# A change to a kernel

A Trainium2 kernel in raw Bass. Each change is traced through the code before it is run; then its result is given, and at the end why.

## The inputs

From the reference program:

~~~python
kernel_name = 'mk_flamingo_gated_d2_seqx_r8_9a86ac'
~~~

The reference program's inputs, by name, type and shape:

~~~text
x: float32 [4, 256, 256]
ctx_512: float32 [4, 256, 64]
g_xattn: float32 [2]
g_ffn: float32 [2]
L0_xattn_W0: float32 [8, 64, 32]
L0_xattn_a_self0: float32 [8, 32]
L0_xattn_a_neigh0: float32 [8, 32]
L0_xattn_b0: float32 [8, 32]
L0_xattn_W1: float32 [8, 256, 32]
L0_xattn_a_self1: float32 [8, 32]
L0_xattn_a_neigh1: float32 [8, 32]
L0_xattn_b1: float32 [8, 32]
L0_ffn_gate_w: float32 [704, 256]
L0_ffn_up_w: float32 [704, 256]
L0_ffn_down_w: float32 [256, 704]
L0_ffn_gate_s: float32 [704]
L0_ffn_up_s: float32 [704]
L0_ffn_down_s: float32 [256]
L1_xattn_Wq: float32 [64, 64]
L1_xattn_Wk: float32 [64, 64]
L1_xattn_gamma_raw: float32 []
L1_ffn_gate_w: float32 [8, 256]
L1_ffn_w1: float32 [8, 512, 256]
L1_ffn_w2: float32 [8, 256, 512]
L1_ffn_w3: float32 [8, 512, 256]
~~~

## The kernel

This version passes the check below. Parts that the changes do not touch are left out, as marked.

~~~python
from contextlib import ExitStack
import concourse.bass as bass
from concourse import mybir
F32, I32, U32, BF16 = mybir.dt.float32, mybir.dt.int32, mybir.dt.uint32, mybir.dt.bfloat16
ALU = mybir.AluOpType
ACT = mybir.ActivationFunctionType
AX = mybir.AxisListType
P = 128
B, N, C = 4, 256, 256
T = B * N // P
D = 64
H, FO = 8, 32
# ... lines 13 to 15 left out
FULL = INTER // P
TAIL = INTER - FULL * P
E, F = 8, 512
TOPK = max(1, int(N * 0.3))
ROUNDS = -(-TOPK // 8)
GUESS, AIM, SLOPES = 0.524, TOPK - 9, (100.0, 140.0)
HUGE = 2.0 ** 100
# ... lines 23 to 32 stand in the diff
EPS = 1e-5
BIG = 1e10
# ... lines 35 to 42 left out
def build(nc, x_in, ctx2_in, g_xattn, g_ffn, gamma, w0_in, w0T_in, b0_in, w1_in, w1T_in, a_in, b1_in,
          gw_in, uw_in, dw_in, gs_in, us_in, ds_in, wq_in, wk_in, rg_in, e1_in, e3_in, e2_in,
          out, force_general=False):
    xn3_dram = nc.dram_tensor("xn3_rows", [B * N, C], F32, kind="Internal").ap()
    f_dram = [nc.dram_tensor(f"graph_rows{b}", [N, C], F32, kind="Internal").ap() for b in range(B)]
    ctx = ExitStack()
    with ctx:
        def sb(name, shape, dt=F32):
            return ctx.enter_context(nc.sbuf_tensor(name, shape, dt))
        def sem(name):
            return ctx.enter_context(nc.semaphore(name))
        PS = ctx.enter_context(nc.psum_tensor("PS", [P, 8, 512], F32))
        ident = sb("ident", [P, P])
        ident16 = sb("ident16", [P, P], BF16)
        ones = sb("ones", [P, P])
        before = sb("before", [P, P])
        ones16 = sb("ones16", [P, P], BF16)
        before16 = sb("before16", [P, P], BF16)
# ... lines 61 to 70 stand in the diff
        node16 = sb("node16", [P, 2], BF16)
        x = sb("x", [P, T, C])
# ... lines 73 to 85 left out
        e1 = sb("e1", [P, E * 1024])
        e3 = sb("e3", [P, E * 1024])
        e2 = sb("e2", [P, E * 1024])
# ... lines 89 to 123 left out
        work = sb("work", [P, 2, N])
# ... lines 125 to 180 left out
        spare = sb("spare", [P, E])
        left = sb("left", [P, E])
# ... lines 183 to 197 stand in the diff
        sli = sb("sli", [P, 2 * T], I32)
        sji = sb("sji", [P, 2 * T], I32)
        spi = sb("spi", [P, 2 * T], I32)
# ... lines 201 to 203 left out
        RB = sb("RB", [P, 6, 2 * T, NL], BF16)
        PA = h0T[:, 0, 0:4 * P].bitcast(BF16).rearrange("p (t n) -> p t n", t=2 * HT)
        PB = h0T[:, 1, :].bitcast(BF16).rearrange("p (t n) -> p t n", t=2 * T)
        ids = [sb("ids_early", [P, E], U32), sb("ids_late", [P, NL], U32)]
        rest_ids = [sb("rest_early", [P, E]), sb("rest_late", [P, NL])]
# ... lines 209 to 214 stand in the diff
        hhT = [hT[:, 2 + q, :] for q in range(2)]
        xgT = [hT[:, 5, q * C:(q + 1) * C].rearrange("p (k n) -> p k n", k=2) for q in range(2)]
# ... lines 217 to 233 left out
        consts = sem("consts")
# ... lines 235 to 239 left out
        pool_passed = sem("pool_passed")
# ... lines 241 to 308 left out
        eoff_ready = sem("eoff_ready")
        blocks_ready = sem("blocks_ready")
        list_done = sem("list_done")
# ... lines 312 to 317 stand in the diff
        up1_done = sem("up1_done")
        up3_done = sem("up3_done")
        silu_ready = sem("silu_ready")
        gated = sem("gated")
        hhT_done = sem("hhT_done")
        hhT_copied = sem("hhT_copied")
        y_done = sem("y_done")
        y_scaled = sem("y_scaled")
        sidx_set = sem("sidx_set")
        scattered = sem("scattered")
# ... lines 328 to 335 left out
        TURN_BANK = (6, 7, 5, 7)
        KEPT_BANK = 6
        COUNT_BANK = (0, 5)
        LIST_AT = ((2, 0), (6, C), (7, 0), (5, 0))
        Y_BANK = 6
# ... lines 341 to 370 left out
        DVE_ORDER = [("split_bias", 0), ("hidden_elu", 0), ("hidden_elu", 1), ("top", 0), ("hot", 0), ("feat_elu", 0, 0), ("feat_elu", 0, 1),
# ... lines 372 to 383 left out
                     ("ids", 0), ("odds", 0), ("ffn_down", 2),
                     ("attn_stats", 2), ("ffn_down", 3), ("attn_stats", 3), ("attn_scale", 2), ("keep", 1),
                     ("attn_scale", 3), ("gate", 0), ("attn", 1), ("attn_out", 2), ("moe_stats", 2),
# ... lines 387 to 393 stand in the diff
                      ("gather", 0), ("gather", 1), ("gather", 2), ("gather", 3), ("attn_stats", 2), ("attn_stats", 3),
# ... lines 395 to 401 stand in the diff
        HEAD_STEPS = 12
        PRE_STEPS, MID_STEPS, POST_STEPS = 8, 7, 6
# ... lines 404 to 418 stand in the diff
            xv = x_in.rearrange("(t p) c -> p t c", p=P)
            sp.dma_start(ctx2[:, 0:N], ctx2_in[:, 0:N]).then_inc(ctx_loaded[0], 16)
            sp.dma_start(w0x[:, 0:H * FO], w0_in).then_inc(w0_loaded, 16)
            sp.dma_start(w1x[:, :, 0:H * FO], w1_in.rearrange("(k p) n -> p k n", p=P)).then_inc(w1_loaded, 16)
            sp.dma_start(x[:, 0:HT, :], xv[:, 0:HT, :]).then_inc(x_loaded[0], 16)
            sp.dma_start(ctx2[:, N:2 * N], ctx2_in[:, N:2 * N]).then_inc(ctx_loaded[1], 16)
            sp.dma_start(gates[:, 0:2], rows(g_xattn)).then_inc(gates_loaded, 16)
            sp.dma_start(gates[:, 2:4], rows(g_ffn)).then_inc(gates_loaded, 16)
            sp.dma_start(gates[:, 4:5], rows(gamma)).then_inc(gates_loaded, 16)
            sp.dma_start(x[:, HT:T, :], xv[:, HT:T, :]).then_inc(x_loaded[1], 16)
            def load_up(w, src):
                sp.dma_start(w[:, :, :], src.rearrange("(k p) n -> p k n", p=P)).then_inc(ffn_loaded, 16)
# ... lines 431 to 433 left out
            def load_weights(e, pieces):
                for w, src in pieces:
                    sp.dma_start(w[:, e * 1024:(e + 1) * 1024], src[e]).then_inc(experts_loaded[e], 16)
# ... lines 437 to 460 left out
            for p, (t, n) in enumerate(PARTS):
                if p == 2:
                    sp.wait_ge(ffn_u_done, 2 * FULL)
                    sp.wait_ge(ffn_g_done, 2 * IT)
                    for e in (5, 6):
                        load_weights(e, ((e1, e1_in), (e3, e3_in)))
                    sp.wait_ge(down_done, len(PARTS))
                    for e in (5, 6):
                        load_weights(e, ((e2, e2_in),))
                sp.wait_ge(x3_ready, p + 1)
                sp.dma_start(out.rearrange("(t p) c -> p t c", p=P)[:, t:t + n, :],
                             xr[:, t:t + n, :]).then_inc(out_stored[p], 16)
                sp.wait_ge(xn_ready, XT["turn_moe", p] + 1)
                sp.dma_start(xn3_dram.rearrange("(t p) c -> p t c", p=P)[:, t:t + n, :],
                             xn[:, t % HT:t % HT + n, :]).then_inc(rows_stored[p], 16)
# ... lines 476 to 481 stand in the diff
            def own(ins):
                done[0] += 1
                ins.then_inc(pool_done, 1)
                pool.wait_ge(pool_done, done[0])
            pool.memset(ones[:, :], 1.0).then_inc(ones_ready, 1)
            pool.memset(b1_rows[:, 0, :], 0.0).then_inc(b1_row_zero, 1)
            pool.iota(later_part[:, 1:2], [[0, 1]], base=0, channel_multiplier=1, allow_small_or_imprecise_dtypes=True).then_inc(b1_row_zero, 1)
            pool.memset(nhalf[:, :], -0.5).then_inc(consts, 1)
            pool.memset(one8[:, :], 1.0).then_inc(consts, 1)
            own(pool.memset(ident[:, :], 0.0))
            pool.affine_select(out=ident[:, :], in_=ident[:, :], compare_op=ALU.not_equal, fill=1.0,
                               base=0, pattern=[[-1, P]], channel_multiplier=1).then_inc(consts, 1)
            own(pool.memset(before[:, :], 1.0))
            pool.affine_select(out=before[:, :], in_=before[:, :], compare_op=ALU.is_gt, fill=0.0,
                               base=0, pattern=[[1, P]], channel_multiplier=-1).then_inc(consts, 1)
            pool.memset(ones16_bias[:, :], 1.0).then_inc(consts, 1)
# ... lines 498 to 509 stand in the diff
                pool.iota(token[:, 0, h * 2 * HT:(h + 1) * 2 * HT], [[0, 2], [P, HT]], base=h * HT * P - PAD,
                          channel_multiplier=0, **small).then_inc(consts, 1)
            pool.iota(token[:, 1, :], [[0, 2 * T]], base=0, channel_multiplier=1, **small).then_inc(consts, 1)
            pool.memset(dw[0:P - TAIL, FULL, :], 0.0).then_inc(consts, 1)
            pool.memset(hT[0:P - TAIL, FULL, :], 0.0).then_inc(consts, 1)
            pool.wait_ge(consts, 4)
            pool.tensor_copy(ident16[:, :], ident[:, :]).then_inc(consts, 1)
            pool.tensor_copy(before16[:, :], before[:, :]).then_inc(consts, 1)
            pool.memset(half_power[:, :], 0.5).then_inc(consts, 1)
            pool.memset(norms[:, :, :], 0.0).then_inc(consts, 1)
            own(pool.iota(node[:, :], [[P, 2]], base=0, channel_multiplier=1, **small))
            pool.tensor_copy(node16[:, :], node[:, :]).then_inc(consts, 1)
            pool.wait_ge(consts, CONSTS)
            bound = pool.to_reg(B * N - 1)
# ... lines 524 to 531 left out
            def spread(h):
                cols = slice(h * HT, (h + 1) * HT)
# ... lines 534 to 540 left out
            def gather_rows(b):
                pool.wait_ge(index_ready, b // 2 + 1)
                pool.wait_ge(feat_stored[b], 16)
                for t in range(2 * b, 2 * b + 2):
                    pool.sem_inc(pool_passed)
                    pool.indirect_dma_start(
                        out=picked[:, t, :], out_offset=None, in_=f_dram[b],
                        in_offset=bass.IndirectOffsetOnAxis(ap=gix[:, t:t + 1], axis=0),
                        bounds_check=last_node, oob_is_err=False).then_inc(row_picked[t], 16)
# ... lines 550 to 552 left out
            def gather(j):
                h, at = place(j)
                if j % E == 0:
                    pool.wait_ge(list_ready, h + 1)
                    wait_rows(h)
                if j in (0, HT):
                    pool.wait_ge(a2_ready, HT + j)
                if j >= E:
                    pool.wait_ge(xgT_done, j - E + 1)
                pool.sem_inc(pool_passed)
                pool.indirect_dma_start(
                    out=xg[j % E], out_offset=None, in_=xn3_dram[0:(HN, B * N)[h], :],
                    in_offset=bass.IndirectOffsetOnAxis(ap=ids[h][:, at:at + 1], axis=0),
                    bounds_check=(half_bound, bound)[h], oob_is_err=False).then_inc(gathered[j % E], 16)
            def scatter(j):
                h, at = place(j)
                if j == 0:
                    pool.wait_ge(out_stored[0], 16)
                    pool.wait_ge(out_stored[1], 16)
# ... lines 572 to 602 stand in the diff
                    deviations(name, *at)
                elif name == "hidden_low":
# ... lines 605 to 607 left out
                elif name == "gather_rows":
                    gather_rows(*at)
                elif name == "gather":
# ... lines 611 to 634 stand in the diff
            act.dma_start(b0[:, :], b0_in).then_inc(b0_loaded, 16)
            act.wait_ge(b1_row_zero, 2)
            act.dma_start(b1_rows[0:3, 0, :], b1_in.rearrange("h f -> (h f)").rearrange("(a n) -> a n", a=1).to_broadcast([3, C])).then_inc(b1_row_loaded, 16)
# ... lines 638 to 644 left out
            def mix_in(h):
                act.wait_ge(qk_done, 1)
                act.activation(mix, PS[:, 2, 0:D], copy).then_inc(qk_copied, 1)
# ... lines 648 to 652 left out
            def sims(h):
                for q in range(2 * h, 2 * h + 2):
                    act.wait_ge(sim_done, q + 1)
                    act.activation(sim[:, 2 * q:2 * q + 2, :],
                                   PS[:, SIM_BANK[q], :].rearrange("p (a n) -> p a n", a=2),
                                   copy, scale=1.0 / 16.0).then_inc(sim_copied, 1)
# ... lines 659 to 781 left out
            def copy_x_over(j, q):
                act.wait_ge(xgT_done, j + 1)
                act.activation(xgT[q], PS[:, 4, q * 256:(q + 1) * 256].rearrange("p (k n) -> p k n", k=2),
                               copy).then_inc(xgT_copied, 1)
            def copy_x(j):
                if j >= 2:
                    act.wait_ge(up3_done, j - 1)
                copy_x_over(j, j % 2)
            def silu_over(j, q):
                act.wait_ge(up1_done, j + 1)
                act.activation(th[:, q, :], PS[:, q, :], ACT.Silu).then_inc(silu_ready, 1)
            def silu(j):
                if j >= 2:
                    act.wait_ge(gated, j - 1)
                silu_over(j, j % 2)
            def copy_hhT(o, q):
                act.wait_ge(hhT_done, o + 1)
                act.activation(hhT[q], PS[:, 5, :], copy).then_inc(hhT_copied, 1)
            def scale_y(j):
                h, at = place(j)
# ... lines 802 to 815 stand in the diff
                         gates=gates_in, graph_check=graph_check, turn_ffn=turn_ffn, ffn_up=ffn_up, turn_moe=turn_moe)
# ... lines 817 to 841 stand in the diff
            def own(ins):
                done[0] += 1
                ins.then_inc(dve_done, 1)
                dve.wait_ge(dve_done, done[0])
            def mark(ins):
                done[0] += 1
                ins.then_inc(dve_done, 1)
                return done[0]
            def after(n):
                dve.wait_ge(dve_done, n)
# ... lines 852 to 1048 left out
            def index(h):
                cols = slice(h * HT, (h + 1) * HT)
                dve.wait_ge(composed, h + 1)
                dve.tensor_scalar(gix[:, cols], PS[:, HOT_BANK[h], 8:8 + HT], float(N - 1), None, ALU.min).then_inc(index_ready, 1)
# ... lines 1053 to 1263 left out
            def shares(h):
# ... lines 1265 to 1289 left out
                else:
                    for n in range(3):
                        for g in range(2):
                            cols = slice(g * 2 * HT, (g + 1) * 2 * HT)
# ... lines 1294 to 1296 left out
            def tokens(h):
                if h == 0:
                    for n in range(2):
# ... lines 1300 to 1306 stand in the diff
                                                token[:, n, :].unsqueeze(2).to_broadcast([P, 2 * T, NL]), ALU.mult)
                ins.then_inc(rh_ready, 1)
            def places(to, at, n):
# ... lines 1310 to 1324 left out
            def spare_slots(h):
# ... lines 1326 to 1331 left out
                own(dve.tensor_tensor(column[:, 0], slot[:, 0], iota_c[:, :].unsqueeze(2).to_broadcast([P, E, HT]), ALU.add))
            def ranks_late():
                read_tally(1)
# ... lines 1335 to 1346 stand in the diff
                                                   in1=base[:, :].unsqueeze(2).to_broadcast([P, E, HT]),
                                                   op0=ALU.is_ge, op1=ALU.mult)
# ... lines 1349 to 1366 left out
            def take_ids(h):
                n = (E, NL)[h]
                bank, col = LIST_AT[2 * h]
# ... lines 1370 to 1375 stand in the diff
                bank, col = LIST_AT[2 * h + 1]
                got = PS[:, bank, col:col + 3 * n]
                dve.wait_ge(list_done, 2 * h + 2)
                own(dve.tensor_copy(coef[h][:, :], got[:, 0:n]))
# ... lines 1380 to 1391 stand in the diff
                dve.tensor_tensor(hh[me], th[:, me, :], PS[:, 2 + me, :], ALU.mult).then_inc(gated, 1)
            def gate(j):
                if j >= 2:
                    dve.wait_ge(y_done, j - 1)
# ... lines 1396 to 1402 stand in the diff
            for stage in DVE_ORDER:
                name, *at = stage
# ... lines 1405 to 1417 stand in the diff
                for _ in range(n):
                    pe.matmul(PS[:, bank, 0:P], ones[:, :], ones[:, :], start=True, stop=True)
            def stay_warm(n, bank):
# ... lines 1421 to 1633 left out
            def count(h):
# ... lines 1635 to 1639 left out
                to = PS[:, COUNT_BANK[h], 0:E * (HT + 1)].rearrange("p (e t) -> p e t", e=E)
# ... lines 1641 to 1644 left out
            def block_list(v):
# ... lines 1646 to 1648 left out
                bank, col = LIST_AT[v]
# ... lines 1650 to 1655 left out
                for n in range(n_tokens):
                    if n % 4 == 0 and what == 0:
                        pe.wait_ge(ph_ready, (2 * h) + n // 4 + 1)
                    mm = pe.matmul(PS[:, bank, col:col + n_cols * n_blocks].rearrange("p (a b) -> p a b", a=n_cols),
                                   at[:, n, :], R[:, first:first + n_cols, n, :], start=(n == 0), stop=(n == n_tokens - 1))
                mm.then_inc(list_done, 1)
# ... lines 1662 to 1679 stand in the diff
                        mm = pe.matmul(PS[:, bank + q, f * P:(f + 1) * P], w[:, k * F + f * P:k * F + (f + 1) * P],
                                       xgT[q][:, k, :], start=(k == 0), stop=(k == 1))
                mm.then_inc(ready, 1)
            def up1(j):
                pe.wait_ge(xgT_copied, j + 1)
                if j >= 2:
                    pe.wait_ge(gated, j - 1)
                e = expert_of(j)
                if j < E:
                    pe.wait_ge(experts_loaded[e], 16 * 3)
                up(W1[e], 0, j % 2, up1_done)
            def up3(j):
                up(W3[expert_of(j)], 2, j % 2, up3_done)
            def down(j):
                q = j % 2
                pe.wait_ge(gated, j + 1)
                if j == 0:
                    pe.wait_ge(x3_ready, 3)
                if j >= 1:
                    pe.wait_ge(y_scaled, j)
                for f in range(F // P):
# ... lines 1701 to 1725 stand in the diff
                         turn_moe=turn_moe, router=router)
            pe.wait_ge(ones_ready, 1)
            open_clock_gate(WARM_UP, 7)
# ... lines 1729 to 1765 stand in the diff
    import concourse.bacc as bacc
# ... lines 1767 to 1769 left out
    def columns(v, at):
        last = np.zeros(P, v.dtype)
# ... lines 1772 to 1779 left out
    def expert(w, k):
        e, n, kp = w.shape
        return w.reshape(e, n, k, P).transpose(0, 3, 2, 1).reshape(e, P, k * n)
# ... lines 1783 to 1807 left out
~~~

## The check

Each version is built for the chip and then run in the instruction-level simulator with its race detector on. The run must end, and the outputs must be finite and agree with the reference within bounds. A version can fail by a data race, a semaphore race, a deadlock, NaN or inf, wrong values, a read of memory that it has not written, or a refusal by the build. The simulator fills memory that was never written with NaN and refuses most reads of bytes that still belong to an earlier tile.

## Change 1, to the kernel above

~~~diff
--- before.py
+++ after.py
@@ -23,10 +23,13 @@
 SLOTS = 2 * B * N
 EARLY = (0, 1, 2, 3, 4, 7, 5, 6)
 LATE = (1, 2, 3, 4, 5, 6, 7, 0)
-STATIC = 2 * E - 1
-OVER = 14
-NO = OVER + 2
+PACKS = (E + 5, E + 6)
+STATIC = 2 * E + len(PACKS)
+HALF = P // 2
+NH = 24
+NO = NH // 2
 NL = E + NO
+MOST = 6 * 2
 PAD = 4096
 HT = T // 2
 HN = HT * P
@@ -61,10 +64,11 @@
         ones16_bias = sb("ones16_bias", [P, P], BF16)
         iota_p = sb("iota_p", [P, P])
         iota_e = sb("iota_e", [P, E])
-        iota_q = sb("iota_q", [P, E])
+        iota_h = sb("iota_h", [P, MOST])
+        later_half = sb("later_half", [P, 1])
         iota_c = sb("iota_c", [P, E])
         iota_w = sb("iota_w", [P, E])
-        iota_b = sb("iota_b", [P, NL])
+        iota_b = sb("iota_b", [P, NH])
         token = sb("token", [P, 2, 2 * T])
         nhalf = sb("nhalf", [P, HT])
         node = sb("node", [P, 2])
@@ -183,15 +187,16 @@
         slot = sb("slot", [P, 2, E, HT])
         early = sb("early", [P, E, HT])
         column = sb("column", [P, 2, E, HT])
-        nb = sb("nb", [P, E, E - 2])
+        nb = sb("nb", [P, E, MOST])
         nblk = sb("nblk", [P, E])
         incl = sb("incl", [P, E])
         base = sb("base", [P, E])
         one8 = sb("one8", [P, E])
         ecmp = sb("ecmp", [P, 16, E])
         which = ecmp[:, :, :].rearrange("p a b -> p (a b)").rearrange("p (t n) -> p t n", t=T)
-        eblk = sb("eblk", [P, NO])
-        eoff = sb("eoff", [P, NO], I32)
+        ehalf = sb("ehalf", [P, NH, E])
+        eblk = sb("eblk", [P, NH])
+        eoff = sb("eoff", [P, NH], I32)
         blocks = sb("blocks", [P, 2], I32)
         past = sb("past", [P, 2, E, HT])
         slf = sb("slf", [P, 2 * T])
@@ -209,6 +214,11 @@
         coef = [sb("coef_early", [P, E]), sb("coef_late", [P, NL])]
         gidx = [sb(f"gidx{q}", [P, 1], U32) for q in range(2)]
         sidx = [sb(f"sidx{q}", [P, 1], U32) for q in range(2)]
+        pack_row = sb("pack_row", [P, 2])
+        pack_ids = sb("pack_ids", [P, 2], U32)
+        twice = sb("twice", [P, 2])
+        same = [work[:, p, :] for p in range(2)]
+        raw = [z[0][:, p * C:(p + 1) * C] for p in range(2)]
         xg = [sim[:, s, :] for s in range(E)]
         yv = [a2[:, s, :] for s in range(E)]
         hh = [hT[:, q, :] for q in range(2)]
@@ -312,6 +322,14 @@
         list_ready = sem("list_ready")
         coef_ready = sem("coef_ready")
         gidx_set = sem("gidx_set")
+        row_numbers = sem("row_numbers")
+        rows_spread = sem("rows_spread")
+        same_ready = sem("same_ready")
+        staged = [sem(f"staged{p}") for p in range(2)]
+        staged_more = sem("staged_more")
+        gathered_more = sem("gathered_more")
+        merge_done = sem("merge_done")
+        merged = sem("merged")
         gathered = [sem(f"gathered{s}") for s in range(E)]
         xgT_done = sem("xgT_done")
         xgT_copied = sem("xgT_copied")
@@ -387,7 +405,7 @@
                      ("attn_out", 3), ("moe_stats", 3), ("norm_moe", 2), ("spare", 0), ("norm_moe", 3), ("shares", 0), ("gate", 1),
                      ("choices", 2), ("coefs", 0), ("choices", 3), ("gate", 2),
                      ("onehots", 1), ("gate", 3), ("odds", 1), ("ranks", 1), ("gate", 4), ("tokens", 1), ("ids", 1), ("experts", 0),
-                     ("gate", 5), ("shares", 1), ("gate", 6), ("coefs", 1)]
+                     ("gate", 5), ("shares", 1), ("gate", 6), ("coefs", 1), ("gate", 7), ("same", 0)]
         POOL_ORDER = [("hidden_low", 0), ("hidden_low", 1), ("gather_rows", 0), ("gather_rows", 1), ("norm_var", 0), ("norm_var", 1), ("gather_rows", 2), ("spread", 0), ("spread", 1),
                       ("gather_rows", 3), ("norm_var", 2), ("norm_var", 3),
                       ("attn_stats", 0), ("attn_stats", 1), ("moe_stats", 0), ("moe_stats", 1),
@@ -395,7 +413,9 @@
                       ("gather", 4), ("gather", 5), ("gather", 6), ("gather", 7), ("moe_stats", 2), ("moe_stats", 3),
                       ("scatter", 0), ("scatter", 1), ("scatter", 2), ("scatter", 3), ("gather", 8), ("scatter", 4), ("gather", 9),
                       ("scatter", 5), ("gather", 10), ("scatter", 6), ("gather", 11), ("scatter", 7), ("gather", 12), ("scatter", 8),
-                      ("gather", 13), ("gather", 14)]
+                      ("gather", 13), ("scatter", 9), ("gather", 14), ("scatter", 10), ("gather", 15), ("scatter", 11),
+                      ("gather", 16), ("scatter", 12), ("gather", 17), ("scatter", 13), ("scatter", 14), ("scatter", 15),
+                      ("scatter", 16), ("scatter", 17)]
         order = lambda steps, names: {step: n for n, step in enumerate(s for s in steps if s[0] in names)}
         LN = order(DVE_ORDER, ("norm_var", "attn_stats", "moe_stats"))
         XT = order(PE_ORDER, ("turn_ffn", "turn_moe"))
@@ -404,15 +424,22 @@
         BATCH_STEPS = PRE_STEPS + MID_STEPS + POST_STEPS + 2 * H * HEAD_STEPS
         def pairs_in_use(engine):
             engine.wait_ge(blocks_ready, 1)
-            return engine.value_load(blocks[0:1, 1:2], min_val=0, max_val=OVER // 2)
+            return engine.value_load(blocks[0:1, 1:2], min_val=0, max_val=(NH - 1) // 4)
         def place(j):
             if j < E:
                 return 0, EARLY[j]
-            return 1, j - E
+            if j in PACKS:
+                return 1, E + PACKS.index(j)
+            return 1, j - E - (len(PACKS) if j > PACKS[-1] else 0)
         def expert_of(j):
-            return EARLY[j] if j < E else LATE[j - E]
+            h, at = place(j)
+            return LATE[at] if h else at
         def kept_in(j):
-            return j % E if j < STATIC else 1
+            return j % E
+        def staged_in(p):
+            return [slice(e * 1024, (e + 1) * 1024) for e in (LATE[2 * p], LATE[2 * p + 1])]
+        def freed_by(p):
+            return [E + 2 * p, E + 2 * p + 1]
         block = ctx.enter_context(nc.Block())
         @block.sync
         def _(sp):
@@ -476,6 +503,29 @@
             for p in range(len(PARTS)):
                 sp.wait_ge(out_stored[p], 16)
                 sp.wait_ge(rows_stored[p], 16)
+            def row_of(half):
+                return sp.value_load(eoff[0:1, half], min_val=0, max_val=(E - 1) * P)
+            def stage(w, src, cols, row, signal):
+                sp.dma_start(w[:, cols], src.rearrange("e p n -> (e p) n")[bass.ds(row, P), :]).then_inc(signal, 16)
+            sp.wait_ge(eoff_ready, 1)
+            for p in range(len(PACKS)):
+                for n in range(2):
+                    cols, free, row = staged_in(p)[n], freed_by(p)[n], row_of(slice(2 * p + n, 2 * p + n + 1))
+                    sp.wait_ge(up1_done, free + 1)
+                    stage(e1, e1_in, cols, row, staged[p])
+                    sp.wait_ge(up3_done, free + 1)
+                    stage(e3, e3_in, cols, row, staged[p])
+                    sp.wait_ge(y_done, free + 1)
+                    stage(e2, e2_in, cols, row, staged[p])
+            pairs = pairs_in_use(sp)
+            with sp.Fori(0, pairs) as i:
+                for q in range(2):
+                    v = i * 2 + q
+                    sp.wait_ge(y_done, v + (STATIC - 1))
+                    for n in range(2):
+                        row = row_of(bass.ds(v * 2 + (4 + n), 1))
+                        for w, src in ((e1, e1_in), (e3, e3_in), (e2, e2_in)):
+                            stage(w, src, staged_in(q)[n], row, staged_more)
         @block.gpsimd
         def _(pool):
             done = [0]
@@ -498,12 +548,14 @@
             small = dict(allow_small_or_imprecise_dtypes=True)
             pool.iota(iota_p[:, :], [[1, P]], base=0, channel_multiplier=0, **small).then_inc(consts, 1)
             pool.iota(iota_e[:, :], [[1, E]], base=0, channel_multiplier=0, **small).then_inc(consts, 1)
-            pool.iota(iota_q[:, :], [[P, E]], base=0, channel_multiplier=0, **small).then_inc(consts, 1)
+            pool.iota(iota_h[:, :], [[HALF, MOST]], base=P, channel_multiplier=0, **small).then_inc(consts, 1)
+            own(pool.memset(later_half[:, :], 0.0))
+            own(pool.memset(later_half[HALF:P, :], float(PAD)))
             own(pool.iota(iota_w[:, :], [[-P, E]], base=E * P, channel_multiplier=0, **small))
             pool.memset(iota_w[:, 0:1], 0.0).then_inc(consts, 1)
             own(pool.iota(iota_c[:, :], [[P, E]], base=-P, channel_multiplier=0, **small))
             pool.memset(iota_c[:, 0:1], float((E - 1) * P)).then_inc(consts, 1)
-            pool.iota(iota_b[:, :], [[1, NL]], base=0, channel_multiplier=0, **small).then_inc(consts, 1)
+            pool.iota(iota_b[:, :], [[1, NH]], base=0, channel_multiplier=0, **small).then_inc(consts, 1)
             pool.memset(Os[:, :, :, :], 0.0).then_inc(consts, 1)
             pool.memset(ones16[:, :], 1.0).then_inc(consts, 1)
             for h in range(2):
@@ -572,31 +624,20 @@
                 if j == E:
                     pool.wait_ge(out_stored[2], 16)
                     pool.wait_ge(out_stored[3], 16)
-                pool.wait_ge(y_scaled, j + 1)
+                rows_to = ids[h][:, at:at + 1]
+                if j in PACKS:
+                    p = PACKS.index(j)
+                    rows_to = pack_ids[:, p:p + 1]
+                    pool.wait_ge(same_ready, 1)
+                    pool.wait_ge(merged, p + 1)
+                else:
+                    pool.wait_ge(y_scaled, j + 1)
                 if j:
                     pool.wait_ge(scattered, 16 * j)
                 pool.sem_inc(pool_passed)
                 pool.indirect_dma_start(
-                    out=out, out_offset=bass.IndirectOffsetOnAxis(ap=ids[h][:, at:at + 1], axis=0),
+                    out=out, out_offset=bass.IndirectOffsetOnAxis(ap=rows_to, axis=0),
                     in_=yv[kept_in(j)], in_offset=None,
-                    bounds_check=bound, oob_is_err=False, compute_op=ALU.add).then_inc(scattered, 16)
-            def gather_over(v, q):
-                pool.tensor_copy(gidx[q][:, :], ids[1][:, bass.ds(v + E, 1)]).then_inc(gidx_set, 1)
-                pool.wait_ge(gidx_set, v + 1)
-                pool.sem_inc(pool_passed)
-                pool.indirect_dma_start(
-                    out=xg[q], out_offset=None, in_=xn3_dram,
-                    in_offset=bass.IndirectOffsetOnAxis(ap=gidx[q][:, 0:1], axis=0),
-                    bounds_check=bound, oob_is_err=False).then_inc(gathered[q], 16)
-            def scatter_over(v, q):
-                pool.tensor_copy(sidx[q][:, :], ids[1][:, bass.ds(v + E, 1)]).then_inc(sidx_set, 1)
-                pool.wait_ge(sidx_set, v + 2)
-                pool.wait_ge(y_scaled, v + (STATIC + 2))
-                pool.wait_ge(scattered, v * 16 + 16 * (STATIC + 1))
-                pool.sem_inc(pool_passed)
-                pool.indirect_dma_start(
-                    out=out, out_offset=bass.IndirectOffsetOnAxis(ap=sidx[q][:, 0:1], axis=0),
-                    in_=yv[q], in_offset=None,
                     bounds_check=bound, oob_is_err=False, compute_op=ALU.add).then_inc(scattered, 16)
             for name, *at in POOL_ORDER:
                 if (name, *at) in LN:
@@ -611,24 +652,38 @@
                     gather(*at)
                 elif name == "scatter":
                     scatter(*at)
-            gather(STATIC)
-            for v in range(2):
-                pool.wait_ge(xgT_done, E + v + 1)
-                gather_over(v, v)
-            for j in range(E + 1, STATIC):
-                scatter(j)
             pairs = pairs_in_use(pool)
             with pool.Fori(0, pairs) as i:
                 for q in range(2):
                     v = i * 2 + q
-                    pool.wait_ge(xgT_done, v + (STATIC + 2))
-                    pool.wait_ge(gathered[q], i * 16 + 16 * 3)
-                    gather_over(v + 2, q)
-                    scatter_over(v - 1, 1 - q)
-            scatter_over(pairs * 2 - 1, 1)
-            pool.wait_ge(scattered, pairs * 32 + 16 * (STATIC + 1))
-            for q in range(2):
-                pool.wait_ge(gathered[q], pairs * 16 + 16 * 3)
+                    column = ids[1][:, bass.ds(v + (E + 2), 1)]
+                    pool.tensor_copy(gidx[0][:, :], column).then_inc(gidx_set, 1)
+                    for n in range(2):
+                        pool.tensor_copy(sidx[n][:, :], column).then_inc(gidx_set, 1)
+                    pool.wait_ge(gidx_set, v * 3 + 3)
+                    pool.wait_ge(xgT_done, v + STATIC)
+                    pool.sem_inc(pool_passed)
+                    pool.indirect_dma_start(
+                        out=xg[q], out_offset=None, in_=xn3_dram,
+                        in_offset=bass.IndirectOffsetOnAxis(ap=gidx[0][:, 0:1], axis=0),
+                        bounds_check=bound, oob_is_err=False).then_inc(gathered_more, 16)
+                    pool.sem_inc(pool_passed)
+                    pool.memset(sidx[0][HALF:P, :], PAD).then_inc(sidx_set, 1)
+                    pool.wait_ge(sidx_set, v * 2 + 1)
+                    pool.sem_inc(pool_passed)
+                    pool.memset(sidx[1][0:HALF, :], PAD).then_inc(sidx_set, 1)
+                    pool.wait_ge(sidx_set, v * 2 + 2)
+                    pool.wait_ge(y_scaled, v + (STATIC + 1))
+                    for n in range(2):
+                        pool.wait_ge(scattered, v * 32 + (16 * STATIC + 16 * n))
+                        pool.sem_inc(pool_passed)
+                        pool.indirect_dma_start(
+                            out=out, out_offset=bass.IndirectOffsetOnAxis(ap=sidx[n][:, 0:1], axis=0),
+                            in_=yv[q], in_offset=None,
+                            bounds_check=bound, oob_is_err=False, compute_op=ALU.add).then_inc(scattered, 16)
+                    pool.wait_ge(scattered, v * 32 + (16 * STATIC + 32))
+                    pool.wait_ge(gathered_more, v * 16 + 16)
+            pool.wait_ge(scattered, pairs * 64 + 16 * STATIC)
         @block.scalar
         def _(act):
             copy = ACT.Copy
@@ -802,14 +857,17 @@
                 if at == place(h * E)[1]:
                     act.wait_ge(coef_ready, h + 1)
                 act.wait_ge(y_done, j + 1)
-                if j >= E:
-                    act.wait_ge(scattered, 16 * (j - E + 1 if j < STATIC else 10))
-                act.activation(yv[kept_in(j)], PS[:, Y_BANK, (j % 2) * C:(j % 2 + 1) * C], copy,
+                to = yv[kept_in(j)]
+                if j in PACKS:
+                    to = raw[PACKS.index(j)]
+                elif j >= E:
+                    act.wait_ge(scattered, 16 * (j - E + 1))
+                act.activation(to, PS[:, Y_BANK, (j % 2) * C:(j % 2 + 1) * C], copy,
                                scale=coef[h][:, at:at + 1]).then_inc(y_scaled, 1)
-            def scale_y_over(j, q):
-                act.wait_ge(y_done, j + 1)
-                act.activation(yv[q], PS[:, Y_BANK, q * C:(q + 1) * C], copy, scale=coef[1][:, bass.ds(j - E, 1)])\
-                   .then_inc(y_scaled, 1)
+            def copy_merged(p):
+                act.wait_ge(merge_done, p + 1)
+                act.wait_ge(scattered, 16 * (PACKS[p] - E + 1))
+                act.activation(yv[kept_in(PACKS[p])], PS[:, 7, p * C:(p + 1) * C], copy).then_inc(merged, 1)
             steps = dict(mix=mix_in, queries=queries, sims=sims, count=count, weights=weights, sigmoids=sigmoids,
                          sum_x=sum_x, sum_ctx=sum_ctx, sum_hidden=sum_hidden, hot=graph_hot, choice=choice,
                          hidden=hidden, feat=graph_feat, attn_scale=attn_scale, norm_moe=norm_moe, odds=odds, copy_x=copy_x, silu=silu, scale_y=scale_y,
@@ -817,25 +875,28 @@
             for name, *at in ACT_ORDER:
                 if name in steps:
                     steps[name](*at)
-            for j in range(7, STATIC + 1):
-                silu(j)
-                copy_x(j + 1)
-                scale_y(j - 1)
+            for j in range(7, STATIC + 2):
+                if j < STATIC:
+                    silu(j)
+                if j - 1 in PACKS:
+                    copy_hhT(PACKS.index(j - 1), (j - 1) % 2)
+                if j - 2 in PACKS:
+                    copy_merged(PACKS.index(j - 2))
+                if j + 1 < STATIC:
+                    copy_x(j + 1)
+                if j <= STATIC:
+                    scale_y(j - 1)
             pairs = pairs_in_use(act)
             with act.Fori(0, pairs) as i:
                 for q in range(2):
-                    j = i * 2 + (STATIC + 1 + q)
-                    act.wait_ge(gated, j - 1)
-                    silu_over(j, q)
-                    copy_hhT(i * 2 + q, 1 - q)
-                    act.wait_ge(up3_done, j)
-                    copy_x_over(j + 1, 1 - q)
-                    act.wait_ge(scattered, i * 32 + 16 * (STATIC + q - 1))
-                    scale_y_over(j - 1, 1 - q)
-            copy_hhT(pairs * 2, 1)
-            last = pairs * 2 + STATIC
-            act.wait_ge(scattered, pairs * 32 + 16 * (STATIC - 1))
-            scale_y_over(last, 1)
+                    v = i * 2 + q
+                    copy_x_over(v + STATIC, q)
+                    silu_over(v + STATIC, q)
+                    copy_hhT(v + len(PACKS), q)
+                    act.wait_ge(scattered, v * 32 + 16 * STATIC)
+                    act.wait_ge(y_done, v + (STATIC + 1))
+                    act.activation(yv[q], PS[:, Y_BANK, q * C:(q + 1) * C], copy, scale=coef[1][:, bass.ds(v + (E + 2), 1)])\
+                       .then_inc(y_scaled, 1)
         @block.vector
         def _(dve):
             done = [0]
@@ -1300,7 +1361,7 @@
                         ins = dve.tensor_tensor(RA[:, n], by_choice(O, 0),
                                                 token[:, n, 0:2 * HT].unsqueeze(2).to_broadcast([P, 2 * HT, E]), ALU.mult)
                 else:
-                    own(dve.tensor_tensor(RB[:, 0], iota_b[:, :].unsqueeze(1).to_broadcast([P, 2 * T, NL]),
+                    own(dve.tensor_tensor(RB[:, 0], iota_b[:, 0:NL].unsqueeze(1).to_broadcast([P, 2 * T, NL]),
                                           sjf[:, :].unsqueeze(2).to_broadcast([P, 2 * T, NL]), ALU.is_equal))
                     for n in range(2):
                         ins = dve.tensor_tensor(RB[:, 1 + n], RB[:, 0],
@@ -1335,12 +1396,12 @@
                 own(dve.tensor_tensor(slot[:, 1], tally[:, 1, :, 0:HT], spare[:, :].unsqueeze(2).to_broadcast([P, E, HT]), ALU.add))
                 dve.tensor_tensor(column[:, 1], slot[:, 1], iota_c[:, :].unsqueeze(2).to_broadcast([P, E, HT]), ALU.add)
                 own(dve.tensor_tensor(left[:, :], spare[:, :], tally[:, 1, :, HT], ALU.add))
-                own(dve.tensor_tensor(nb[:, :, :], left[:, :].unsqueeze(2).to_broadcast([P, E, E - 2]),
-                                      iota_q[:, 1:E - 1].unsqueeze(1).to_broadcast([P, E, E - 2]), ALU.is_gt))
+                own(dve.tensor_tensor(nb[:, :, :], left[:, :].unsqueeze(2).to_broadcast([P, E, MOST]),
+                                      iota_h[:, :].unsqueeze(1).to_broadcast([P, E, MOST]), ALU.is_gt))
                 own(dve.tensor_reduce(nblk[:, :], nb[:, :, :], AX.X, ALU.add))
                 own(dve.tensor_tensor_scan(incl[:, :], one8[:, :], nblk[:, :], 0.0, ALU.mult, ALU.add))
                 own(dve.tensor_tensor(base[:, :], incl[:, :], nblk[:, :], ALU.subtract))
-                own(dve.scalar_tensor_tensor(out=base[:, :], in0=base[:, :], scalar=float(P), in1=iota_w[:, :],
+                own(dve.scalar_tensor_tensor(out=base[:, :], in0=base[:, :], scalar=float(HALF), in1=iota_w[:, :],
                                              op0=ALU.mult, op1=ALU.add))
                 for g in range(2):
                     ins = dve.scalar_tensor_tensor(out=past[:, g], in0=slot[:, g], scalar=float(P),
@@ -1370,6 +1431,8 @@
                 got = PS[:, bank, col:col + 2 * n]
                 dve.wait_ge(list_done, 2 * h + 1)
                 own(dve.tensor_scalar(rest_ids[h][:, :], got[:, 0:n], float(PAD), None, ALU.add))
+                if h == 1:
+                    dve.tensor_tensor(pack_row[:, :], rest_ids[h][:, E:E + 2], got[:, n + E:n + E + 2], ALU.add)
                 dve.tensor_tensor(ids[h][:, :], rest_ids[h][:, :], got[:, n:2 * n], ALU.add).then_inc(list_ready, 1)
             def coefs(h):
                 n = (E, NL)[h]
@@ -1380,12 +1443,26 @@
                 own(dve.tensor_tensor(coef[h][:, :], coef[h][:, :], got[:, n:2 * n], ALU.add))
                 dve.tensor_tensor(coef[h][:, :], coef[h][:, :], got[:, 2 * n:3 * n], ALU.add).then_inc(coef_ready, 1)
             def experts(h):
-                own(dve.tensor_tensor(ecmp[:, 0:NO, :], iota_b[:, 0:NO].unsqueeze(2).to_broadcast([P, NO, E]),
-                                      incl[:, :].unsqueeze(1).to_broadcast([P, NO, E]), ALU.is_gt))
-                own(dve.tensor_reduce(eblk[:, :], ecmp[:, 0:NO, :], AX.X, ALU.add))
-                dve.tensor_scalar(eoff[:, :], eblk[:, :], float(E - 1), 1024.0, ALU.min, ALU.mult).then_inc(eoff_ready, 1)
-                own(dve.tensor_scalar(blocks[:, 0:1], incl[:, E - 1:E], 1.0, None, ALU.add))
-                dve.tensor_scalar(blocks[:, 1:2], blocks[:, 0:1], 1, None, ALU.logical_shift_right).then_inc(blocks_ready, 1)
+                own(dve.tensor_tensor(ehalf[:, :, :], iota_b[:, :].unsqueeze(2).to_broadcast([P, NH, E]),
+                                      incl[:, :].unsqueeze(1).to_broadcast([P, NH, E]), ALU.is_ge))
+                own(dve.tensor_reduce(eblk[:, :], ehalf[:, :, :], AX.X, ALU.add))
+                dve.tensor_scalar(eoff[:, :], eblk[:, :], float(E - 1), float(P), ALU.min, ALU.mult).then_inc(eoff_ready, 1)
+                own(dve.tensor_scalar(blocks[:, 0:1], incl[:, E - 1:E], 1.0, -1.0, ALU.max, ALU.add))
+                dve.tensor_scalar(blocks[:, 1:2], blocks[:, 0:1], 2, None, ALU.logical_shift_right).then_inc(blocks_ready, 1)
+            def same_rows(h):
+                dve.wait_ge(list_ready, 2)
+                for p in range(len(PACKS)):
+                    ins = dve.tensor_scalar(same[p][:, 0:P], ident[:, :], pack_row[:, p:p + 1], None, ALU.mult)
+                ins.then_inc(row_numbers, 1)
+                for p in range(len(PACKS)):
+                    dve.wait_ge(rows_spread, 1)
+                    n = mark(dve.tensor_scalar(same[p][:, P:2 * P], PS[:, 7, p * P:(p + 1) * P], pack_row[:, p:p + 1], None, ALU.is_equal))
+                after(n)
+                for p in range(len(PACKS)):
+                    n = mark(dve.tensor_reduce(twice[:, p:p + 1], same[p][:, P:P + HALF], AX.X, ALU.max))
+                after(n)
+                own(dve.tensor_scalar(twice[:, :], twice[:, :], later_half[:, 0:1], None, ALU.mult))
+                dve.tensor_tensor(pack_ids[:, :], pack_row[:, :], twice[:, :], ALU.add).then_inc(same_ready, 1)
             def gate_block(j, me):
                 dve.wait_ge(silu_ready, j + 1)
                 dve.wait_ge(up3_done, j + 1)
@@ -1396,7 +1473,7 @@
                 gate_block(j, j % 2)
             steps = dict(split_bias=split_bias, onehots=onehots, odds=odds, shares=shares, tokens=tokens, ranks=ranks, spare=spare_slots, ids=take_ids,
                          coefs=coefs, experts=experts, gate=gate, top=top_rows, hot=hot_rows, lead=lead_check, flag=graph_flag, add_graph=add_graph, spread=spread, guess=guess_rows,
-                         move=move, keep=keep, attn_scale=attn_scale, attn_out=attn_out, scales=scales, index=index, scale_down=scale_down,
+                         move=move, keep=keep, same=same_rows, attn_scale=attn_scale, attn_out=attn_out, scales=scales, index=index, scale_down=scale_down,
                          hidden_elu=hidden_elu, feat_elu=feat_elu, graph_check=graph_check, norm_var=norm_var,
                          norm_ffn=norm_ffn, ffn_up=ffn_up, ffn_down=ffn_down, attn_stats=attn_stats, attn=attn, moe_stats=moe_stats, norm_moe=norm_moe,
                          choices=choices)
@@ -1405,13 +1482,11 @@
                 if name in steps:
                     steps[name](*at)
                 search(FILL.get(stage, 0))
-            for j in range(7, STATIC + 1):
+            for j in range(8, STATIC):
                 gate(j)
             with dve.Fori(0, pairs_in_use(dve)) as i:
                 for q in range(2):
-                    j = i * 2 + (STATIC + 1 + q)
-                    dve.wait_ge(y_done, j - 1)
-                    gate_block(j, q)
+                    gate_block(i * 2 + (STATIC + q), q)
         @block.tensor
         def _(pe):
             def open_clock_gate(n, bank):
@@ -1662,18 +1737,16 @@
             W1 = [e1[:, e * 1024:(e + 1) * 1024] for e in range(E)]
             W3 = [e3[:, e * 1024:(e + 1) * 1024] for e in range(E)]
             W2 = [e2[:, e * 1024:(e + 1) * 1024] for e in range(E)]
-            def turn_x_over(j, q, s, gathers):
-                pe.wait_ge(gathered[s], gathers)
-                for k in range(2):
-                    mm = pe.transpose(PS[:, 4, q * 256 + k * P:q * 256 + (k + 1) * P], xg[s][:, k * P:(k + 1) * P],
-                                      ident[:, :])
-                mm.then_inc(xgT_done, 1)
             def turn_x(j):
                 if j == 0:
                     pe.wait_ge(down_read, 3)
                 if j >= 1:
                     pe.wait_ge(xgT_copied, j)
-                turn_x_over(j, j % 2, j % E, 16 * (j // E + 1))
+                pe.wait_ge(gathered[j % E], 16 * (j // E + 1))
+                for k in range(2):
+                    mm = pe.transpose(PS[:, 4, (j % 2) * 256 + k * P:(j % 2) * 256 + (k + 1) * P], xg[j % E][:, k * P:(k + 1) * P],
+                                      ident[:, :])
+                mm.then_inc(xgT_done, 1)
             def up(w, bank, q, ready):
                 for f in range(F // P):
                     for k in range(2):
@@ -1701,25 +1774,38 @@
                     mm = pe.matmul(PS[:, Y_BANK, q * C:(q + 1) * C], hh[q][:, f * P:(f + 1) * P],
                                    W2[expert_of(j)][:, f * C:(f + 1) * C], start=(f == 0), stop=(f == F // P - 1))
                 mm.then_inc(y_done, 1)
-            def up_over(w, bank, q, at, ready):
+            def up_pack(w, bank, q, p, ready):
+                a, b = staged_in(p)
                 for k in range(2):
-                    mm = pe.matmul(PS[:, bank + q, :], xgT[q][:, k, :], w[:, bass.ds(at + k * F, F)],
-                                   start=(k == 0), stop=(k == 1))
+                    for n, cols in enumerate((a, b)):
+                        half_of = slice(n * HALF, (n + 1) * HALF)
+                        mm = pe.matmul(PS[half_of, bank + q, :], xgT[q][:, k, half_of], w[:, cols][:, k * F:(k + 1) * F],
+                                       start=(k == 0), stop=(k == 1))
                 mm.then_inc(ready, 1)
-            def turn_h_over(j, q):
+            def turn_h(j, q):
                 pe.wait_ge(gated, j + 1)
                 for k in range(4):
                     mm = pe.transpose(PS[:, 5, k * P:(k + 1) * P], hh[q][:, k * P:(k + 1) * P], ident[:, :])
                 mm.then_inc(hhT_done, 1)
-            def down_over(o, q, at):
+            def down_pack(j, o, q, p):
                 pe.wait_ge(hhT_copied, o + 1)
-                pe.wait_ge(y_scaled, o + STATIC)
+                pe.wait_ge(y_scaled, j)
+                a, b = staged_in(p)
                 for k in range(4):
-                    mm = pe.matmul(PS[:, Y_BANK, q * C:(q + 1) * C], hhT[q][:, k * P:(k + 1) * P],
-                                   e2[:, bass.ds(at + k * C, C)], start=(k == 0), stop=(k == 3))
+                    for n, cols in enumerate((a, b)):
+                        half_of = slice(n * HALF, (n + 1) * HALF)
+                        mm = pe.matmul(PS[half_of, Y_BANK, q * C:(q + 1) * C], hhT[q][:, k * P + n * HALF:k * P + (n + 1) * HALF],
+                                       e2[:, cols][:, k * C:(k + 1) * C], start=(k == 0), stop=(k == 3))
                 mm.then_inc(y_done, 1)
-            def expert(o):
-                return pe.value_load(eoff[0:1, bass.ds(o, 1)], min_val=0, max_val=(E - 1) * 1024)
+            def spread_rows(h):
+                pe.wait_ge(row_numbers, 1)
+                for p in range(len(PACKS)):
+                    mm = pe.matmul(PS[:, 7, p * P:(p + 1) * P], ones[:, :], same[p][:, 0:P], start=True, stop=True)
+                mm.then_inc(rows_spread, 1)
+            def merge(p):
+                pe.wait_ge(y_scaled, PACKS[p] + 1)
+                pe.wait_ge(same_ready, 1)
+                pe.matmul(PS[:, 7, p * C:(p + 1) * C], same[p][:, P:2 * P], raw[p], start=True, stop=True).then_inc(merge_done, 1)
             steps = dict(count=count, list=block_list, turn_x=turn_x, up1=up1, up3=up3, down=down, mix=mix_weights, queries=queries, sims=sims, weights=weights, hidden=hidden, feat=graph_feat,
                          hot=graph_hot, choice=choice, compose=compose, stay_warm=stay_warm,
                          flag=graph_flag, graph_check=graph_check, turn_ffn=turn_ffn, ffn_up=ffn_up, ffn_down=ffn_down, lost=lost, kept=kept,
@@ -1729,37 +1815,50 @@
             for name, *at in PE_ORDER:
                 if name in steps:
                     steps[name](*at)
-            for j in range(7, STATIC):
-                up1(j)
+            for j in range(7, STATIC + 2):
+                if j in PACKS:
+                    p = PACKS.index(j)
+                    pe.wait_ge(xgT_copied, j + 1)
+                    pe.wait_ge(gated, j - 1)
+                    pe.wait_ge(staged[p], 16 * 6)
+                    up_pack(e1, 0, j % 2, p, up1_done)
+                elif j < STATIC:
+                    up1(j)
                 if j == 7:
                     block_list(3)
-                turn_x(j + 1)
-                up3(j)
-                down(j - 1)
-            pe.wait_ge(eoff_ready, 1)
-            pe.wait_ge(coef_ready, 2)
-            pe.wait_ge(xgT_copied, STATIC + 1)
-            pe.wait_ge(gated, STATIC - 1)
-            up_over(e1, 0, 1, 0, up1_done)
-            turn_x_over(STATIC + 1, 0, 0, 16 * 3)
-            up_over(e3, 2, 1, 0, up3_done)
-            down(STATIC - 1)
+                if j == 9:
+                    spread_rows(0)
+                if j - 1 in PACKS:
+                    if j - 1 == PACKS[0]:
+                        pe.wait_ge(coef_ready, 2)
+                    turn_h(j - 1, (j - 1) % 2)
+                if j - 2 in PACKS:
+                    merge(PACKS.index(j - 2))
+                if j + 1 < STATIC:
+                    turn_x(j + 1)
+                if j in PACKS:
+                    up_pack(e3, 2, j % 2, p, up3_done)
+                elif j < STATIC:
+                    up3(j)
+                if j - 1 in PACKS:
+                    down_pack(j - 1, PACKS.index(j - 1), (j - 1) % 2, PACKS.index(j - 1))
+                elif j <= STATIC:
+                    down(j - 1)
             pairs = pairs_in_use(pe)
             with pe.Fori(0, pairs) as i:
                 for q in range(2):
                     v = i * 2 + q
-                    j = v + (STATIC + 1)
-                    at = expert(v + 1)
-                    pe.wait_ge(xgT_copied, v + (STATIC + 2))
-                    pe.wait_ge(gated, v + STATIC)
-                    up_over(e1, 0, q, at, up1_done)
-                    turn_h_over(v + STATIC, 1 - q)
-                    turn_x_over(j + 1, 1 - q, 1 - q, i * 16 + 16 * (3 + q))
-                    up_over(e3, 2, q, at, up3_done)
-                    last = expert(v)
-                    down_over(v, 1 - q, last)
-            turn_h_over(pairs * 2 + STATIC, 1)
-            down_over(pairs * 2, 1, expert(pairs * 2))
+                    pe.wait_ge(gathered_more, v * 16 + 16)
+                    pe.wait_ge(y_scaled, v + STATIC)
+                    for k in range(2):
+                        mm = pe.transpose(PS[:, 4, q * 256 + k * P:q * 256 + (k + 1) * P], xg[q][:, k * P:(k + 1) * P], ident[:, :])
+                    mm.then_inc(xgT_done, 1)
+                    pe.wait_ge(staged_more, v * 96 + 96)
+                    pe.wait_ge(xgT_copied, v + (STATIC + 1))
+                    up_pack(e1, 0, q, q, up1_done)
+                    up_pack(e3, 2, q, q, up3_done)
+                    turn_h(v + STATIC, q)
+                    down_pack(v + STATIC, v + len(PACKS), q, q)
 _OUT = "out_0_dram"
 def kernel(**inputs):
     import numpy as np
~~~

### Trace

1. Hunks in order.
- Constants: PACKS=(13,14), STATIC=18, NH=24, NO=12, NL=20, MOST=12.
- Buffers: iota_h, later_half, ehalf, pack_row, pack_ids, twice. `same` aliases `work`; `raw` aliases `z[0]`.
- Semaphores: staged, staged_more, gathered_more, merge_done, merged, row_numbers, rows_spread, same_ready.
- Orders: scatters 9..17, gathers 15..17, gate 7, same.
- Helpers: pairs_in_use, place, expert_of, kept_in, staged_in, freed_by.
- SP stages weights. Pool, ACT, DVE and PE get pack steps and a new loop.
- DVE: half-block ranks, experts, same_rows. PE: up_pack, turn_h, down_pack, spread_rows, merge (banks 0-3 and 5-7).

2. Places. j=8..12 give at 0..4, 13 and 14 give 8 and 9, and 15..17 give 5..7. Late experts are 1,2,3,4,5, then 6,7,0. NL=8+12=20 covers every column. RB shrinks from NL 24 to 20 (768 B less), ehalf adds 768 B, nb adds 192 B: growth is small.

3. Half-block arithmetic. nblk counts left > 128+64k, k=0..11. Late tokens 512 plus early overflow 384 make at most 896 > 832, so 12 thresholds suffice. A slot 128+s of expert e has column 128e+s. Adding 64*excl+1024-128e gives 1024+64*excl+s. For e=0, iota_c is 896 and iota_w is 0: again 1024+s. ehalf counts incl <= v, which names the owner of half v. eoff is at most 7*128=896, and 896+128=1024 rows is in bounds.

4. Are staged weights written over live ones? Pack 0 uses the slots of experts 1 and 2, last used at j=8 and 9. SP waits `up1_done, free + 1`, then up3_done and y_done, each before its own array. Pack 1 uses experts 3 and 4 (j=10, 11). Blocks 12, 15, 16, 17 need 5, 6, 7, 0, untouched. Six DMAs per pack give 96, and PE waits `staged[p], 16 * 6`.

5. Legality of up_pack. Stationary is xgT[:, k, 64 columns], moving is 512 columns, output partitions 0-63 or 64-127 in one bank. Two groups are open at once, each with its own start. The Trainium skill's PSUM page says clearing is per bank and 32-partition quadrant, so the halves do not clear each other. The same covers down_pack.

6. Schedule at j=13..16. PE j=13 needs xgT_copied 14 (ACT copy_x(13) at j=12) and gated 12. At j=14 PE issues up_pack(14) before turn_h(13), so ACT's silu(14) precedes copy_hhT(0) without a cycle. turn_h(13) needs gated 14, whose up3_done 14 came at PE j=13. down_pack(13) waits hhT_copied 1 and y_scaled 13; ACT's scale_y(12) ended its j=13. At j=15 merge(0) waits y_scaled 14, given at ACT j=14. ACT j=15 then runs copy_hhT(1), copy_merged(0), scale_y(14). Nothing is circular.

7. Bank 7: can merge(1) write while ACT reads merge(0)? merge(1) waits `y_scaled, PACKS[p] + 1` = 15, from scale_y(14), which ACT issues after copy_merged(0); that queue is strict FIFO. Bank 5: turn_h(14) follows down_pack(13), which waited hhT_copied 1. List 3 in bank 5 is read before coef_ready 2, waited for ahead of the first turn_h. List 2 in bank 7 is read before list_ready 2, and spread_rows waits row_numbers behind it.

8. Can `same` block the pipeline? DVE waits rows_spread after gate(7). PE reaches spread_rows at j=9 past up1(9), needing gated 8, already given by gate(7). It also needs xgT_copied 10 from ACT's j=8, which needs up3_done 8. It runs through.

9. Merge values. ones.T @ diag(rows) spreads rows[n] over all partitions. Equality gives a symmetric matrix, legal as lhsT. A token occurs at most once in each half of a pack. twice takes the maximum over first-half columns, and later_half is 4096 only on partitions 64-127, so the later duplicate goes out of bounds. Unused rows are 4096 already. pack_row, written just before ids, is complete by list_ready on the FIFO queue. later_half is written under `own`, before later consts increments. CONSTS is unchanged, as iota_h replaces iota_q.

10. Scatters. Orders name 0..17 once. scatter(13) waits same_ready and merged 1. copy_merged(0) waits scattered 96 and scale_y(17) waits 160, both issued earlier. gather(16) and gather(17) bring gathered[0] and [1] to 48, matching turn_x.

11. Who last used `work` and `z[0]`? The deciding lines are left out; nothing printed conflicts.

12. Loop, v=0 (j=18): SP waits y_done 17; v=1 waits y_done 18, met by the last static down, not by v=0. So six DMAs of v=1 can be in flight beside six of v=0, all on `staged_more`. PE waits `staged_more, v * 96 + 96` = 96 for v=0. Could increments of v=1 fill it? Yes: the Trainium skill's DMA page warns that two DMAs in flight sharing one semaphore can pass the wait early. v=2 needs y_done 19, so only neighbours overlap. This is a real fault whenever the loop runs.

13. blocks = max(incl,1)-1, shifted by 2: incl <= 4 gives `pairs` = 0, incl = 5 gives `pairs` = 1. The average load per expert is 2048/8 = 256 = 128+128, so only excess takes halves. The values are not printed. Two static packs look sized to cover the drawn load, yet incl of 5 is not excluded.

14. Rest of the loop. gathered_more is fully waited each trip. sidx is rewritten only after both scatters finish. yv[q] waits `v * 32 + 16 * STATIC`. PE waits y_scaled v+18 before bank 4. The final wait pairs*64+288 agrees with 4 scatters a pair.

15. Weighing. The static path closes throughout; its riskiest access is bank 7 in merge, closed by `pe.wait_ge(y_scaled, PACKS[p] + 1)`. The shared staged_more would show as a semaphore race if the loop runs. The forecast is a pass with the loop at zero trips, with that race as the main risk.

Verdict before the run: it passes the check (chance of passing: 64 in 100).

### Result

The version failed with a semaphore race.

~~~text
SemaphoreRace: PE (I-3608) waits for semaphore $231 staged_more >= 96, which can be met by SP (I-250) (incremented it to 16), SP (I-251) (incremented it to 32), SP (I-252) (incremented it to 48), SP (I-272) (incremented it to 64), SP (I-273) (incremented it to 80), SP (I-274) (incremented it to 96) and also by SP (I-301) (incremented it to 112), SP (I-302) (incremented it to 128), SP (I-303) (incremented it to 144), SP (I-323) (incremented it to 160), SP (I-324) (incremented it to 176), SP (I-325) (incremented it to 192): on hardware the wait may pass after either.
~~~

## Trying a fix

Step 12 found this: PE's `staged_more` >= 96 is v=0's wait. I-250 to I-252 and I-272 to I-274 are v=0's six stages (16 to 96); I-301 to I-303 and I-323 to I-325 are v=1's (112 to 192). Each parity needs its own count; `staged[q]` supplies it.

~~~diff
--- before.py
+++ after.py
@@ -327,5 +327,4 @@
         same_ready = sem("same_ready")
         staged = [sem(f"staged{p}") for p in range(2)]
-        staged_more = sem("staged_more")
         gathered_more = sem("gathered_more")
         merge_done = sem("merge_done")
@@ -526,5 +525,5 @@
                         row = row_of(bass.ds(v * 2 + (4 + n), 1))
                         for w, src in ((e1, e1_in), (e3, e3_in), (e2, e2_in)):
-                            stage(w, src, staged_in(q)[n], row, staged_more)
+                            stage(w, src, staged_in(q)[n], row, staged[q])
         @block.gpsimd
         def _(pool):
@@ -1854,5 +1853,5 @@
                         mm = pe.transpose(PS[:, 4, q * 256 + k * P:q * 256 + (k + 1) * P], xg[q][:, k * P:(k + 1) * P], ident[:, :])
                     mm.then_inc(xgT_done, 1)
-                    pe.wait_ge(staged_more, v * 96 + 96)
+                    pe.wait_ge(staged[q], i * 96 + 192)
                     pe.wait_ge(xgT_copied, v + (STATIC + 1))
                     up_pack(e1, 0, q, q, up1_done)
~~~

Static staging leaves each `staged[q]` at 96, and PE waits for it before y_done 17. Each trip adds 96, so `i * 96 + 192` is exact. The next increments on the same semaphore need y_done v+19, given only after PE's wait for v. No semaphore is added. The remaining risk is a later fault in the loop, which the first message may have hidden; its other counts and buffer reuses close when recounted. Chance of passing: 83 in 100.

The patched version passed the check.

The run confirms that counting each parity on `staged[q]` removes the race, with no later fault reported; the patched version was not run on a chip. It cures the fault and adds no order: `v` = 0 and `v` = 1 may still be staged side by side. Raising SP's guard to `v + STATIC` would be another place to mend, at the cost of that overlap.

## Why change 1 failed

The deciding rule is the one that step 12 takes from the Trainium skill's DMA page. Where a wait counts DMA increments, an increment outside the awaited count is safe only when it is ordered after the wait, or after the increments that the wait counted. Here it was ordered after neither.

Before the change the loop staged nothing: `up_over` picked resident weights by offset, and each expert's loads had their own `experts_loaded[e]`.

On a chip. `up_pack(e1, 0, q, q, up1_done)` could therefore run on partly landed weights; this was not run.

The trace in hindsight. Step 12 found the race and its arithmetic correctly. Steps 13 and 15 then discounted it. Step 13 said that two static packs "look sized to cover the drawn load", and step 15 forecast a pass with "the loop at zero trips". No printed line supported that.

The printed code pointed the other way. `nblk` counts a half as soon as `left` exceeds 128, and step 13's own average of 256 per expert lies exactly on the 128 + 128 limit. Any uneven load puts some experts above it, and each 64 further tokens cost another half. An `incl` of 5 is enough for `pairs` = 1, and one trip already issues both groups. The message shows that the second group did issue in the run. The value of `pairs` was not provable from the print.

To carry over. When a new loop stages DMAs ahead into alternating slots, check whether the guard before group v + 1 comes after the consumer's wait on group v, or after the increments of group v that this wait counts; if it comes after neither, one shared counter is a race. Do not discount it by assuming that a data-dependent loop makes no trips when the average load sits on the threshold.
